# A change to a kernel

A Trainium2 kernel in raw Bass. Each change is traced through the code before it is run; then its result is given, and at the end why.

## The inputs

From the reference program:

~~~python
kernel_name = 'mk_gnn_resnorm_d4_gnn_r16_52c12a'
~~~

The reference program's inputs, by name, type and shape:

~~~text
x: float32 [6250, 32]
src: int32 [200000]
dst: int32 [200000]
edge_attr_16: float32 [200000, 16]
edge_attr_2: float32 [200000, 2]
edge_attr_32: float32 [200000, 32]
L0_gnn_eps: float32 [1]
L1_gnn_beta: float32 [1]
L2_gnn_weight: float32 [25, 32, 32]
L2_gnn_root_weight: float32 [32, 32]
L2_gnn_bias: float32 [32]
L3_gnn_edge_W: float32 [5, 16, 8]
L3_gnn_edge_b: float32 [5, 8]
L3_gnn_pre_W: float32 [5, 4, 24, 8]
L3_gnn_pre_b: float32 [5, 4, 8]
L3_gnn_post_W: float32 [5, 4, 32, 8]
L3_gnn_post_b: float32 [5, 4, 8]
L3_gnn_lin_W: float32 [5, 32, 32]
L3_gnn_lin_b: float32 [5, 32]
~~~

## The kernel

This version passes the check below. Parts that the changes do not touch are left out, as marked.

~~~python
from contextlib import ExitStack
import concourse.bass as bass
from concourse import mybir
F32 = mybir.dt.float32
I32 = mybir.dt.int32
BF16 = mybir.dt.bfloat16
F16 = mybir.dt.float16
ALU = mybir.AluOpType
ACT = mybir.ActivationFunctionType
AXX = mybir.AxisListType.X
NN = 6250
NC = 49
NP = 128 * NC
E = 200000
J = 1568
NE = 128 * J
C = 56
NCH = J // C
H = 14
NG = J // H
GR = 7
NGR = NC // GR
# ... lines 23 to 29 stand in the diff
C1 = 28
N1 = J // C1
class Chain:
    def __init__(self, sem):
        self.sem, self.n = sem, 0
    def up(self, instruction):
        self.n += 1
        return self.n
class Named:
    def __init__(self, make, tag, names, ended=()):
        self.sems, self.base = {}, {}
        free = list(ended)
        for n in names.split():
            self.sems[n], self.base[n] = free.pop(0) if free else (make(f"{tag}_{n}"), 0)
    def __getitem__(self, name):
        return self.sems[name]
    def at(self, name, value):
        return self.sems[name], self.base[name] + value
    def over(self, **ended):
        return [(self.sems[n], self.base[n] + v) for n, v in ended.items()]
def program(nc, x, src, dst, ea16, ea2, ea32, eps, beta, w2, root2, bias2,
            eW, eb, pW, pb, poW, pob, lW, lb, out):
    ctx = ExitStack()
    with ctx:
        ctx.enter_context(nc.allow_non_contiguous_dma(reason="small weights, flags and index rows"))
        def sem(name):
            return ctx.enter_context(nc.semaphore(name))
        def dram(name, shape, dt=F32):
            return nc.dram_tensor(name, shape, dt, kind="Internal").ap()
        def sb(st, name, shape, dt=F32):
            return st.enter_context(nc.sbuf_tensor(name, shape, dt))
# ... lines 61 to 65 left out
        AT = dram("AT", [16 * J, 128])
# ... lines 67 to 74 left out
        W1 = dram("W1", [NE + 16, 34])
        W2 = dram("W2", [NE + 16, 32])
        W3 = dram("W3", [NE + 16, 64])
# ... lines 78 to 84 stand in the diff
        iot = sb(ctx, "iot", [128, 128], BF16)
        ioti = sb(ctx, "ioti", [128, 128], I32)
        iotp = sb(ctx, "iotp", [128, 1])
# ... lines 88 to 104 left out
        cs = sb(ctx, "cnts", [128, NC])
# ... lines 106 to 113 left out
        ramp = sb(ctx, "ramp", [128, PG])
        bigs = sb(ctx, "bigs", [128, 2])
        class Ones:
            def __init__(self, st_, tag, full):
                self.AL = [sb(st_, tag + f"AL{i}", [128, H, 128], BF16) for i in range(2)]
                self.AH = [sb(st_, tag + f"AH{i}", [128, H, NC], BF16) for i in range(2)]
                self.ex = sb(st_, tag + "ex", [128, NC + 1])
# ... lines 121 to 129 stand in the diff
            o_pl = sb(ph, "opl", [128, 1], I32)
            o_kf = sb(ph, "okf", [128, J])
            o_pf = sb(ph, "opf", [128, 1])
            o_vi = sb(ph, "ovi", [128, J])
            o_vs = sb(ph, "ovs", [128, 2])
        with ExitStack() as ph:
            a_pos = sb(ph, "posd", [128, J], I32)
            with ExitStack() as ph2:
                a_Ki = sb(ph2, "aKi", [128, J], I32)
                a_lo = sb(ph2, "alo", [128, J])
                a_lob = sb(ph2, "alob", [128, J], BF16)
                a_hib = sb(ph2, "ahib", [128, J], BF16)
                AO_ = Ones(ph2, "a", True)
# ... lines 143 to 157 left out
        stb = sb(ctx, "stb", [128, 4, NC])
# ... lines 159 to 164 left out
        CO = sb(ctx, "co", [128, 5, 32])
        rc = sb(ctx, "rc", [128, NC])
        has = sb(ctx, "has", [128, NC])
# ... lines 168 to 174 stand in the diff
        lobd = sb(l0, "lobd", [128, J], BF16)
        hibd = sb(l0, "hibd", [128, J], BF16)
        BD = Ones(l0, "bd", False)
        G0 = [sb(l0, f"l0g{i}", [128, C, 32]) for i in range(2)]
        with ExitStack() as ph:
            k_ki = sb(ph, "ki", [128, J], I32)
            k_kf = sb(ph, "kf", [128, J])
            k_lo = sb(ph, "klo", [128, J])
            k_q = sb(ph, "kq", [128, J])
            k_pli = sb(ph, "pli", [128, 1], I32)
# ... lines 185 to 191 stand in the diff
                self.wn = sb(st_, tag + "wn", [64, 128])
                self.cn = sb(st_, tag + "cn", [64, 128])
                self.row = sb(st_, tag + "row", [128, 64])
                self.row2 = sb(st_, tag + "row2", [128, 64])
        with ExitStack() as ph:
# ... lines 197 to 200 left out
            F0 = Fix(ph, "f0")
        l0.close()
        with ExitStack() as ph:
# ... lines 204 to 210 left out
            M1 = sb(ph, "l1m", [128, J + 1])
            ev = sb(ph, "l1e", [128, C1])
# ... lines 213 to 247 left out
        with ExitStack() as ph:
# ... lines 249 to 262 left out
            on = sb(ph, "l2n", [128, C1, 2])
            O2 = [sb(ph, f"l2o{i}", [128, C1, 32]) for i in range(2)]
# ... lines 265 to 291 stand in the diff
        s_pads, s_zeroed = sem("pad_rows_stored"), sem("starts_zeroed")
        od = Named(sem, "order", "vec keys sum")
        met, met_sort = sem("all_met"), sem("all_met_in_sort")
        RANK = ("split oh used cnted base first p_oh at m1 hist cs csr lk red lb0 lb1 rows_t rows_c rows_w0 rows_w1")
        ra, rb, rd = Named(sem, "sorted", RANK), Named(sem, "bysrc", RANK), Named(sem, "bydst", "oh used cnted base first")
        def ranked(r):
            return r.over(split=1, oh=NG, used=NG, cnted=2, base=1, first=1, p_oh=NG, at=NG, m1=NG, hist=J + 1, cs=J,
                          csr=J, lk=NG, red=2 * NG, lb0=8 * NG, lb1=8 * NG, rows_t=13, rows_c=13, rows_w0=112,
                          rows_w1=96)
        sk = Named(sem, "sortkeys", "keys vec")
        so = Named(sem, "reorder", "pl0 pl1 packed ql0 ql1 unpacked qs0 qs1", ranked(ra))
        ss = Named(sem, "scattered", "sc0 sc1")
        sg = Named(sem, "seg", "vec keys pe pt out")
        sh = Named(sem, "segsrc", "vec keys pe pt out", sg.over(vec=2, keys=32, pe=1, pt=2, out=1))
        s_srcs, s_xin = sem("srcs_here"), sem("x_here")
        vec = sem("vector_chain")
        f_ = Named(sem, "fix", "row lastT carry carryT new back")
        ngs = [sem(f"node_rows_{g}") for g in range(NGR)]
        s_np = sem("node_places")
        ln = Named(sem, "norm", "var root")
        z0 = Named(sem, "l0", "g0 g1 e0 e1 added relu mask scan lay o0 o1")
        z1 = Named(sem, "l1", "sq root tab hat tabd hatd g0 g1 g2 k0 starts s0 s1 fill score ev em prod scan o0 o1 "
                              "cells celld sent0 sent1 row lastT fa fea fb feb carry carryT ma mea fixed")
        w3 = Named(sem, "w3", "zero loaded mm made", rd.over(oh=NG, used=NG, cnted=2, base=1))
# ... lines 316 to 322 stand in the diff
                   + z1.over(root=2, tab=2, hat=1, tabd=16, hatd=16, s0=16 * 28, s1=16 * 28, fill=N1, score=2 * N1,
                             ev=N1, em=N1, prod=N1, scan=N1, o0=16 * 28, o1=16 * 28, cells=16, celld=512,
# ... lines 325 to 345 left out
        def consts_v(e, vc):
# ... lines 347 to 354 left out
            vc.up(e.tensor_copy(iotP, ioti[:, :]).then_inc(vec, 1))
# ... lines 356 to 398 left out
            e.tensor_copy(o_kf[:, :], o_ki[:, :]).then_inc(od["vec"], 1)
            e.tensor_copy(o_pf[:, :], o_pl[:, :]).then_inc(od["vec"], 1)
            e.wait_ge(od["vec"], 3)
            e.tensor_tensor(o_vi[:, 1:J], o_kf[:, 1:J], o_kf[:, 0:J - 1], ALU.is_lt).then_inc(od["vec"], 1)
            e.tensor_tensor(o_vi[:, 0:1], o_kf[:, 0:1], o_pf[:, :], ALU.is_lt).then_inc(od["vec"], 1)
            e.wait_ge(od["vec"], 5)
            e.tensor_reduce(o_vs[:, 0:1], o_vi[:, :], AXX, ALU.add).then_inc(od["vec"], 1)
            e.memset(o_vs[:, 1:2], 1.0).then_inc(od["vec"], 1)
            e.wait_ge(od["sum"], 1)
            e.tensor_scalar(flag[:, :], ps[0][0:1, 0:1], 1.0, None, ALU.min).then_inc(od["vec"], 1)
# ... lines 409 to 411 left out
        def split_key_v(e, vc, Kf, rk, ti, lo, lob, hib, signal):
            a = vc.up(e.tensor_scalar(ti[:, :], Kf[:, :], 1.0 / 49, 0.5 / 49, ALU.mult, ALU.add).then_inc(vc.sem, 1))
            e.wait_ge(vc.sem, a)
            a = vc.up(e.tensor_copy(lo[:, :], ti[:, :]).then_inc(vc.sem, 1))
            e.wait_ge(vc.sem, a)
            a = vc.up(e.scalar_tensor_tensor(out=rk[:, :], in0=lo[:, :], scalar=-49.0, in1=Kf[:, :],
                                             op0=ALU.mult, op1=ALU.add).then_inc(vc.sem, 1))
            e.wait_ge(vc.sem, a)
            a = vc.up(e.tensor_scalar(Kf[:, :], rk[:, :], 0.0, None, ALU.is_lt).then_inc(vc.sem, 1))
            e.wait_ge(vc.sem, a)
            vc.up(e.tensor_tensor(lo[:, :], lo[:, :], Kf[:, :], ALU.subtract).then_inc(vc.sem, 1))
            a = vc.up(e.scalar_tensor_tensor(out=hib[:, :], in0=Kf[:, :], scalar=49.0, in1=rk[:, :],
                                             op0=ALU.mult, op1=ALU.add).then_inc(vc.sem, 1))
            e.wait_ge(vc.sem, a)
            e.tensor_copy(lob[:, :], lo[:, :]).then_inc(signal, 1)
        def rows_t(e, r, lo, ready=1):
            e.wait_ge(r["split"], ready)
            for i in range(13):
                w = min(128, J - 128 * i)
                if i >= 2:
                    e.wait_ge(r["rows_c"], i - 1)
                e.transpose(ps[i % 2][0:w, 0:128], lo[:, 128 * i:128 * i + w], ident[:, :]).then_inc(r["rows_t"], 1)
# ... lines 434 to 445 left out
        def one_hots_v(e, b, g, lob, hib, signal):
# ... lines 447 to 449 left out
            e.tensor_tensor(b.AL[s][:, :, :], iotP[:, None, :].to_broadcast([128, H, 128]),
                            lob[:, g * H:(g + 1) * H, None].to_broadcast([128, H, 128]),
                            ALU.is_equal).then_inc(signal, 1)
        def histogram_v(e, vc, r, b, lob, hib, cnt_t, first_t, bank, bank2):
# ... lines 454 to 459 left out
            e.wait_ge(r["used"], NG)
            e.tensor_copy(cnt_t[:, :], ps[bank][:, 0:NC]).then_inc(r["cnted"], 1)
# ... lines 462 to 471 left out
        def histogram_t(e, r, b, bank, bank2):
            for g in range(NG):
                s = g % 2
                e.wait_ge(r["oh"], g + 1)
                for j in range(H):
                    i = e.matmul(ps[bank][:, 0:NC], b.AL[s][:, j, :], b.AH[s][:, j, :],
                                 start=(g == 0 and j == 0), stop=(g == NG - 1 and j == H - 1))
                i.then_inc(r["used"], 1)
                if g < NG - 1:
                    yield
# ... lines 482 to 488 stand in the diff
                for k in range(2):
                    bk = lbanks[2 * s + k]
                    a = vc.up(e.tensor_tensor(b.pr[:, :, :], ps[bk][:, 0:7 * NC].rearrange("p (a b) -> p a b", a=7),
                                              b.AH[s][:, 7 * k:7 * k + 7, :], ALU.mult).then_inc(vc.sem, 1))
                    e.wait_ge(vc.sem, a)
                    with nc.allow_low_precision(reason="integers under 2**24"):
                        e.tensor_reduce(pos[:, g * H + 7 * k:g * H + 7 * k + 7], b.pr[:, :, :], AXX,
                                        ALU.add).then_inc(r["red"], 1)
                    e.wait_ge(r["red"], 2 * g + k + 1)
            for g in range(NG):
                s = g % 2
                one_hots_v(e, b, g, lob, hib, r["p_oh"])
# ... lines 501 to 511 stand in the diff
            sums(NG - 1)
        def places_t(e, r, b, first_t, bank, lbanks):
            e.wait_ge(r["first"], 1)
            e.matmul(ps[bank][:, 0:NC], ident[:, :], first_t[:, :], start=True, stop=False,
                     skip_group_check=True).then_inc(r["hist"], 1)
            for g in range(NG):
                s = g % 2
                e.wait_ge(r["p_oh"], g + 1)
                for j in range(H):
                    i = g * H + j
                    bk = lbanks[2 * s + j // 7]
                    o = NC * (j % 7)
                    e.wait_ge(r["cs"], i + 1)
                    e.matmul(ps[bank][:, 0:NC], b.AL[s][:, j, :], b.AH[s][:, j, :], start=False, stop=False,
                             skip_group_check=True).then_inc(r["hist"], 1)
                    if j == 0:
# ... lines 528 to 534 stand in the diff
                    m = e.matmul(ps[bk][:, o:o + NC], b.M1[s][:, j, :], b.AH[s][:, j, :], start=False, stop=True,
                                 skip_group_check=True)
                m.then_inc(r["lk"], 1)
                yield
        def places_s(e, r, b, bank):
            for g in range(NG):
# ... lines 541 to 549 stand in the diff
                s = g % 2
                if g == 0:
                    e.wait_ge(r["rows_w0"], 16 * 7)
                    e.wait_ge(r["rows_w1"], 16 * 6)
                if g >= 2:
                    e.wait_ge(r["m1"], g - 1)
                e.dma_start(b.LB[s][:, :, :], KT[g * H:(g + 1) * H, :].rearrange("(o j) p -> o j p", o=1)
                            .to_broadcast([128, H, 128])).then_inc(r[f"lb{s}"], 16)
                yield
        def run(steps):
            for _ in steps:
                pass
# ... lines 562 to 565 left out
        def sort_v(e):
            vc = Chain(sk["vec"])
            e.wait_ge(*sk.at("keys", 16))
            a = vc.up(e.tensor_copy(a_Kf[:, :], a_Ki[:, :]).then_inc(vc.sem, 1))
            e.wait_ge(vc.sem, a)
# ... lines 571 to 577 stand in the diff
                e.wait_ge(*so.at(f"pl{s}", 16 * 5 * (c // 2 + 1)))
                if c >= 2:
# ... lines 580 to 598 left out
        def sort_t(e):
# ... lines 600 to 602 left out
            e.wait_ge(ra["lk"], NG)
            meet_sort(e, 0)
            meet_sort(e, 1)
        def sort_s(e):
            rows_s(e, ra, a_ktb)
            run(places_s(e, ra, AO_, 2))
            e.wait_ge(ra["cs"], J)
# ... lines 610 to 714 left out
        def dst_segments_sp(e):
            e.dma_start(k_ki[:, :], dkeys).then_inc(sg["keys"], 16)
# ... lines 717 to 719 left out
        def dst_segments_v(e, vc):
            e.memset(k_pli[:, :], -1).then_inc(sg["vec"], 1)
            e.wait_ge(*sg.at("keys", 32))
            vc.up(e.tensor_copy(k_kf[:, :], k_ki[:, :]).then_inc(vec, 1))
            vc.up(e.tensor_copy(k_plf[:, :], k_pli[:, :]).then_inc(vec, 1))
            a = vc.up(e.tensor_copy(k0i[:, :], k_ki[:, 0:1]).then_inc(vec, 1))
            e.wait_ge(vec, a)
            segments_v(e, vc, sg, k_kf, k_plf, m01, mneg, pe, feq, contT, wT, k_q, segf)
            e.wait_ge(*sg.at("out", 1))
            split_key_v(e, vc, k_kf, k_q, k_ki, k_lo, lobd, hibd, sg["vec"])
            e.wait_ge(*sg.at("vec", 2))
# ... lines 731 to 737 stand in the diff
        def node_view(t):
            return t.rearrange("(p c) f -> p c f", p=128)
        def layernorm_v(e, vc, y, o, c0, c1, k, signal):
# ... lines 741 to 758 left out
            e.tensor_tensor(ov, yv, var[:, :, None].to_broadcast([128, n, 32]), ALU.mult).then_inc(signal, 1)
# ... lines 760 to 767 left out
        def fix_g_row(e, F, table, width, feq_t, k):
            e.indirect_dma_start(F.row[:, 0:width], None, table,
                                 bass.IndirectOffsetOnAxis(ap=feq_t[:, 0:1], axis=0)).then_inc(f_["row"], 16)
        def fix_g_back(e, F, table, width, feq_t, k):
            e.wait_ge(f_["new"], k + 1)
            e.indirect_dma_start(table, bass.IndirectOffsetOnAxis(ap=feq_t[:, 0:1], axis=0),
                                 F.row2[:, 0:width], None).then_inc(f_["back"], 16)
            e.wait_ge(f_["back"], 16 * (k + 1))
        def fix_t(e, F, lastcol, width, k):
            e.transpose(ps[6][0:width, 0:128], lastcol, ident[:, :]).then_inc(f_["lastT"], 1)
            e.wait_ge(f_["carry"], k + 1)
            e.transpose(ps[7][:, 0:width], F.cTr[0:width, :], ident[0:width, 0:width]).then_inc(f_["carryT"], 1)
        def fix_v(e, vc, F, width, kind, cT, wTt, k):
            b = vc.up(e.tensor_scalar(F.wn[:, :], wTt[:, :], -1.0, BIG, ALU.add, ALU.mult).then_inc(vec, 1))
            b = vc.up(e.tensor_scalar(F.cn[:, :], cT[:, :], -1.0, BIG, ALU.add, ALU.mult).then_inc(vec, 1))
            m = vc.up(e.memset(F.cTr[:, :], 0.0).then_inc(vec, 1))
            e.wait_ge(f_["lastT"], k + 1)
            a = vc.up(e.tensor_copy(F.eT[0:width, :], ps[6][0:width, 0:128]).then_inc(vec, 1))
            e.wait_ge(vec, a)
            for f0, f1, mx in kind:
                if mx:
                    m = vc.up(e.memset(F.cTr[f0:f1, 0:1], -BIG).then_inc(vec, 1))
# ... lines 790 to 794 left out
                c = vc.up(e.tensor_tensor(F.cTr[f0:f1, 1:128], F.sT[f0:f1, 0:127],
                                          (F.cn if mx else cT)[f0:f1, 1:128],
# ... lines 797 to 800 left out
            e.wait_ge(f_["row"], 16 * (k + 1))
            for f0, f1, mx in kind:
                c = vc.up(e.tensor_tensor(F.row2[:, f0:f1], F.row[:, f0:f1], ps[7][:, f0:f1],
                                          ALU.max if mx else ALU.add).then_inc(vec, 1))
            e.wait_ge(vec, c)
# ... lines 806 to 812 stand in the diff
        def rank_src_s(e):
            for _ in range(NG):
                yield
            yield from places_s(e, rb, B, 2)
        def rank_src_sp(e):
            for _ in range(NG):
                yield
            yield from places_sp(e, rb, B)
        def count_dst_v(e, vc):
            yield from histogram_v(e, vc, rd, BD, lobd, hibd, cnt, first, 3, 7)
# ... lines 823 to 839 left out
        def layer0_g(e):
# ... lines 841 to 843 left out
            e.wait_ge(z0["o0"], 16 * (NCH // 2))
# ... lines 845 to 871 left out
        def layer0_s(e, src_steps):
            def lay(c):
                e.wait_ge(z0["scan"], c + 1)
                if c >= 2:
                    e.wait_ge(z0[f"o{c % 2}"], 16 * (c // 2))
                e.copy(O0[c % 2][:, :, :], OF0[:, :, 1:C + 1].rearrange("p f j -> p j f")).then_inc(z0["lay"], 1)
# ... lines 878 to 891 left out
        def layer0_v(e, vc, src_steps, dst_steps):
            def scan(c):
                e.wait_ge(z0["mask"], c + 1)
                e.wait_ge(z0["relu"], c + 1)
                if c:
                    e.wait_ge(z0["lay"], c)
                    a_ = vc.up(e.tensor_copy(V0[:, :, 0], OF0[:, :, C]).then_inc(vec, 1))
                    e.wait_ge(vec, a_)
                e.tensor_tensor_scan(OF0.rearrange("p f j -> p (f j)"),
                                     MR0.rearrange("p f j -> p (f j)"),
                                     V0.rearrange("p f j -> p (f j)"), 0.0, ALU.mult,
                                     ALU.add).then_inc(z0["scan"], 1)
# ... lines 904 to 1249 left out
        def turn_t(e):
            for c in range(NCH):
                e.wait_ge(kg[f"e{c % 2}"], 16 * (c // 2 + 1))
                for k in range(7):
                    if c and k in (0, 4):
                        e.wait_ge(kg["c"], 2 * c - 1 + k // 4)
                    x_ = e.transpose(ps[k // 4][:, 128 * (k % 4):128 * (k % 4) + 128],
# ... lines 1257 to 1360 left out
        def edges2_v(e, vc):
# ... lines 1362 to 1370 left out
            for c in range(N1):
# ... lines 1372 to 1391 left out
                if c:
                    e.wait_ge(*z2.at("scan", c))
# ... lines 1394 to 1396 left out
                i.then_inc(z2["scan"], 1)
            e.wait_ge(*z2.at("scan", N1))
            fix_v(e, vc, F2, 32, [(0, 32, False)], cTs, wTs, 1)
            a = vc.up(e.tensor_scalar(stb[:, 0, :], cs[:, :], 1.0, None, ALU.max).then_inc(vec, 1))
            e.wait_ge(vec, a)
            a = vc.up(e.reciprocal(stb[:, 0, :], stb[:, 0, :]).then_inc(vec, 1))
# ... lines 1403 to 1416 left out
        def layer3_g(e):
            for l in range(5):
                e.wait_ge(*z3.at("tq", 16 * NGR * (l + 1)))
                for c in range(NCH):
# ... lines 1421 to 1427 stand in the diff
                e.wait_ge(*z3.at("o0", 16 * (l + 1) * NCH // 2))
                e.wait_ge(*z3.at("o1", 16 * (l + 1) * NCH // 2))
                fix_g_row(e, F3, W3, 64, feq, 2 + l)
                fix_g_back(e, F3, W3, 64, feq, 2 + l)
                node_gather_g(e, O3[0][:, 0:NC, :], W3, lastq)
        def layer3_sp(e):
            def products(l, g):
                e.wait_ge(*z3.at("qn", NGR * l + g + 1))
                e.dma_start(node_view(TQ)[:, GR * g:GR * g + GR, :], QN[:, GR * g:GR * g + GR, :]).then_inc(z3["tq"], 16)
            def keys(m):
                j = C * (m // NB3 % NCH) + C - KP + SB * (m % NB3)
                if m >= 2:
                    e.wait_ge(*z3.at("oh", m - 1))
                e.dma_start(KB[m % 2][:, :], KG[j:j + SB, :].rearrange("(o j) p -> o (j p)", o=1).to_broadcast(
                    [128, 128 * SB])).then_inc(z3[f"kb{m % 2}"], 16)
            def load(i):
                if i >= 2:
                    e.wait_ge(*z3.at("mm", 4 * (i - 1)))
                b = 7 * (i % NCH)
                e.dma_start(ET[i % 2][:, :, :], AT.rearrange("(b r) p -> r b p", r=128)[:, b:b + 7, :]).then_inc(
                    z3[f"e{i % 2}"], 16)
            def store(i):
                e.wait_ge(*z3.at("lay", 2 * i + 2))
                e.dma_start(slots(W3, i % NCH * C, C), O3[i % 2][:, :, :]).then_inc(z3[f"o{i % 2}"], 16)
# ... lines 1452 to 1456 left out
            for l in range(5):
                for c in range(NCH):
                    i = l * NCH + c
                    if i + 1 < ALL3:
                        load(i + 1)
# ... lines 1462 to 1469 stand in the diff
                        products(l + 1, g)
                    else:
# ... lines 1472 to 1482 left out
        def layer3_t(e):
            def products(l, g):
                c0, s, k = GR * g, g % 2, NGR * l + g
                e.wait_ge(*z3.at("xc", k + 1))
                if k:
                    e.wait_ge(*z3.at("qn", k))
# ... lines 1489 to 1495 left out
                for c in range(GR):
                    if c in (0, 4):
                        e.wait_ge(*z3.at("xts", 2 * k + (1 if c == 0 else 2)))
                    i = e.matmul(ps[5][:, 64 * c:64 * c + 64], XT[s][:, c, :], BPQ[:, l, :], start=True, stop=True)
                i.then_inc(z3["pq"], 1)
            def pick(r):
                m, c = r // SB, r % SB
# ... lines 1503 to 1509 stand in the diff
                x_.then_inc(z3["pk"], 1)
            def mix(l, i, d):
# ... lines 1512 to 1514 left out
                if m:
                    e.wait_ge(*z3.at("eev", m))
                for k in range(2 * d, min(2 * d + 2, 7)):
                    x_ = e.matmul(ps[3][:, 256 * (k % 2):256 * (k % 2) + 256], ET[i % 2][:, k, :],
                                  WR[:, l, :, :].rearrange("p a b -> p (a b)"), start=True, stop=True)
                x_.then_inc(z3["mm"], 1)
            for g in range(NGR):
                products(0, g)
            for l in range(5):
                e.wait_ge(*z3.at("xts", 2 * NGR * (l + 1)))
                e.wait_ge(*z3.at("qn", NGR * (l + 1)))
                for c in range(NCH):
                    i = l * NCH + c
                    if c == 0:
                        e.wait_ge(*z3.at("parts", l + 1))
                    for k in range(KP):
                        pick(KP * i + k)
                        if k in (10, 15, 17, 19):
                            mix(l, i, (10, 15, 17, 19).index(k))
                i = (l + 1) * NCH
# ... lines 1535 to 1542 stand in the diff
                    if q:
                        e.wait_ge(*z3.at("zts", 2 * q))
                    for c in range(GR):
                        k = c // 4
                        m = e.transpose(ps[k][:, (c % 4) * 128:(c % 4) * 128 + 128], Z[s][:, c, :], ident[:, :])
                        if c == 3:
                            m.then_inc(z3["zt"], 1)
                    m.then_inc(z3["zt"], 1)
                    if q:
                        e.wait_ge(*z3.at("masks", q))
                    for c in range(GR):
                        if c in (0, 4):
                            e.wait_ge(*z3.at("zts", 2 * q + (1 if c == 0 else 2)))
# ... lines 1556 to 1559 left out
        def layer3_s(e):
            def products(l, g):
# ... lines 1562 to 1565 left out
                e.copy(XT[s][:, 0:4, :], ps[3][0:32, 0:512].rearrange("p (a b) -> p a b", a=4)).then_inc(z3["xts"], 1)
                e.wait_ge(*z3.at("xt", 2 * k + 2))
                e.copy(XT[s][:, 4:7, :], ps[4][0:32, 0:384].rearrange("p (a b) -> p a b", a=3)).then_inc(z3["xts"], 1)
            def masks(i, step):
                row = m01[:, None, i % NCH * C:(i % NCH + 1) * C].to_broadcast([128, 32, C])
                if i:
                    e.wait_ge(*z3.at("scan", 4 * (i - 1) + 2 * step + 2))
                if step:
                    e.activation(MR[1][:, :, 1:C + 1], row, ACT.Identity, bias=bigs[:, 1:2],
                                 scale=BIG).then_inc(z3["mr"], 1)
                else:
                    e.copy(MR[0][:, :, 1:C + 1], row).then_inc(z3["mr"], 1)
            def lay(i, step):
                e.wait_ge(*z3.at("scan", 4 * i + 2 * step + 2))
                if i >= 2 and step == 0:
# ... lines 1581 to 1596 stand in the diff
            masks(0, 0)
            masks(0, 1)
# ... lines 1599 to 1618 stand in the diff
                    if l < 4:
                        masks(i + 1, step)
                for g in range(NGR):
                    s, q = g % 2, NGR * l + g
                    e.wait_ge(*z3.at("zt", 2 * q + 1))
                    if q >= 2:
                        e.wait_ge(*z3.at("nmm", q - 1))
                    e.copy(ZT[s][:, 0:4, :], ps[0][:, 0:512].rearrange("p (a b) -> p a b", a=4)).then_inc(z3["zts"], 1)
                    e.wait_ge(*z3.at("zt", 2 * q + 2))
                    e.copy(ZT[s][:, 4:7, :], ps[1][:, 0:384].rearrange("p (a b) -> p a b", a=3)).then_inc(z3["zts"], 1)
# ... lines 1629 to 1632 left out
        def layer3_v(e, vc):
            Zb = O3[0][:, 0:NC, :]
            def products(l, g):
# ... lines 1636 to 1639 left out
                if l:
                    e.wait_ge(*z3.at("tq", 16 * NGR * l))
                e.tensor_tensor(QN[:, c0:c0 + GR, :], pv[:, :, 32:64], C0[:, l, None, :].to_broadcast([128, GR, 32]),
# ... lines 1643 to 1649 stand in the diff
                a = vc.up(e.tensor_copy(QS[:, :, :, 0, :], by_group(QN)).then_inc(vec, 1))
                e.wait_ge(vec, a)
                a = vc.up(e.tensor_tensor(by_group(QR[0]), by_group(QN), QS[:, :, :, 0, :],
# ... lines 1653 to 1659 left out
                e.tensor_copy(QS[:, :, :, 2, :], by_group(QR[1])).then_inc(z3["parts"], 1)
            def one_hots(m, groups):
                if m == NB3 * ALL3:
                    return
                if groups[0] == 0:
                    e.wait_ge(*z3.at(f"kb{m % 2}", 16 * (m // 2 + 1)))
                    if m >= 2:
                        e.wait_ge(*z3.at("pk", SB * (m - 1)))
                for g in groups:
                    x_ = e.tensor_scalar(OH[m % 2][:, g, :], KB[m % 2][:, :], ramp[:, g:g + 1], None, ALU.is_equal)
                if groups[-1] == PG - 1:
# ... lines 1671 to 1714 stand in the diff
                                     psv[:, x0:x1], 0.0, op0, op1).then_inc(z3["scan"], 1)
# ... lines 1716 to 1728 stand in the diff
            for g in range(NGR):
                c0 = GR * g
                e.tensor_copy(XC[:, c0:c0 + GR, :], X[:, c0:c0 + GR, :]).then_inc(z3["xc"], 1)
            one_hots(0, range(PG))
# ... lines 1733 to 1735 left out
            for l in range(5):
                parts(l)
                for c in range(NCH):
                    i = l * NCH + c
                    for k in range(KP):
# ... lines 1741 to 1766 stand in the diff
                    w, zs = [128, GR, 32], Z[s]
                    if q >= 2:
                        e.wait_ge(*z3.at("zt", 2 * (q - 1)))
                    vc.up(e.tensor_copy(zs[:, :, 0:32], XC[:, c0:c1, :]).then_inc(vec, 1))
                    a = vc.up(e.tensor_tensor(nd[:, c0:c1, :], PN[:, c0:c1, :], cnt[:, c0:c1, None].to_broadcast(w),
# ... lines 1772 to 1784 left out
                    e.tensor_tensor(nd[:, c0:c1, :], ps[2][:, 0:32 * GR].rearrange("p (a b) -> p a b", b=32),
                                    CO[:, l, None, :].to_broadcast(w), ALU.add).then_inc(z3["masks"], 1)
                    e.wait_ge(*z3.at("masks", q + 1))
# ... lines 1788 to 1890 left out
        def tensor(e):
            order_t(e)
            with e.If(unordered(e)):
# ... lines 1894 to 1900 stand in the diff
            layer0_t(e, src_steps, dst_steps)
            e.wait_ge(f_["carryT"], 1)
# ... lines 1903 to 1908 left out
            rows_t(e, kg, q_kf, 2)
# ... lines 1910 to 1913 left out
            e.wait_ge(*z2.at("mm", 4 * NC))
# ... lines 1915 to 1962 left out
~~~

## The check

Each version is built for the chip and then run in the instruction-level simulator with its race detector on. The run must end, and the outputs must be finite and agree with the reference within bounds. A version can fail by a data race, a semaphore race, a deadlock, NaN or inf, wrong values, a read of memory that it has not written, or a refusal by the build. The simulator fills memory that was never written with NaN and refuses most reads of bytes that still belong to an earlier tile.

## Change 1, to the kernel above

~~~diff
--- before.py
+++ after.py
@@ -23,7 +23,7 @@
 PG = 10
 PH = 5
 KP = 20
-SB = 5
+SB = 10
 NB3 = KP // SB
 ALL3 = 5 * NCH
 BIG = 3.0e38
@@ -78,7 +78,7 @@
         ps = [ctx.enter_context(nc.psum_tensor(f"ps{i}", [128, 512], F32)) for i in range(4)]
         psv = ctx.enter_context(nc.psum_tensor("psv", [128, 2048], F32))
         ps += [psv[:, 512 * i:512 * i + 512] for i in range(4)]
-        iotP, triP = ps[6][:, 256:384], ps[6][:, 384:512]
+        iotP, triP, loP = ps[6][:, 256:384], ps[6][:, 384:512], ps[6][:, 0:18 * H]
         ident = sb(ctx, "ident", [128, 128])
         slt = sb(ctx, "slt", [128, 128])
         trib = sb(ctx, "trib", [128, 128], BF16)
@@ -121,9 +121,10 @@
                 self.rs = sb(st_, tag + "rs", [128, 2])
                 if full:
                     self.AT = [sb(st_, tag + f"AT{i}", [128, H, 128]) for i in range(2)]
+                    self.EQ = sb(st_, tag + "EQ", [128, H, 128], BF16)
                     self.M1 = [sb(st_, tag + f"M1{i}", [128, H, 128], BF16) for i in range(2)]
                     self.LB = [sb(st_, tag + f"LB{i}", [128, H, 128], BF16) for i in range(2)]
-                    self.Cs = [sb(st_, tag + f"Cs{i}", [128, NC]) for i in range(2)]
+                    self.Cs = sb(st_, tag + "Cs", [128, 8, NC])
                     self.pr = sb(st_, tag + "pr", [128, 7, NC])
         with ExitStack() as ph:
             o_ki = sb(ph, "oki", [128, J], I32)
@@ -168,7 +169,6 @@
         early, bgs, l0 = ExitStack(), ExitStack(), ExitStack()
         p4 = sb(early, "p4", [128, J, 4], I32)
         poss = sb(early, "poss", [128, J], I32)
-        lofs = sb(bgs, "lofs", [128, J])
         lobs = sb(bgs, "lobs", [128, J], BF16)
         hibs = sb(bgs, "hibs", [128, J], BF16)
         B = Ones(bgs, "b", True)
@@ -185,7 +185,11 @@
             k_plf = sb(ph, "plf", [128, 1])
             k_ktb = [sb(ph, f"ksktb{i}", [128, 128], BF16) for i in range(2)]
         class Fix:
-            def __init__(self, st_, tag):
+            def __init__(self, st_, tag, room=None):
+                if room is not None:
+                    self.eT, self.sT, self.cTr, self.wn, self.cn = (room[0:64, 128 * i:128 * i + 128] for i in range(5))
+                    self.row, self.row2 = room[:, 640:704], room[:, 704:768]
+                    return
                 self.eT = sb(st_, tag + "eT", [64, 128])
                 self.sT = sb(st_, tag + "sT", [64, 128])
                 self.cTr = sb(st_, tag + "cT", [64, 128])
@@ -265,27 +269,27 @@
             F2 = Fix(ph, "f2")
         with ExitStack() as ph:
             XC = sb(ph, "xc", [128, NC, 32])
-            QN = sb(ph, "qn", [128, PG * PH, 32])
             PN = RX
             G3 = [sb(ph, f"l3g{i}", [128, C, 32]) for i in range(2)]
             ET = [sb(ph, f"l3t{i}", [128, 7, 128]) for i in range(2)]
             V3 = psv[:, 0:32 * (C + 1)].rearrange("p (f j) -> p f j", j=C + 1)
             OF = [sb(ph, f"l3of{i}", [128, 32, C + 1]) for i in range(2)]
-            MR = [sb(ph, f"l3mr{i}", [128, 32, C + 1]) for i in range(2)]
+            MR = [sb(ph, f"l3mr{i}", [128, 32, C + 1], BF16) for i in range(2)]
             O3 = [sb(ph, f"l3o{i}", [128, C, 64]) for i in range(2)]
             Z, ZT = ([t_[:, :, :].rearrange("p a b -> p (a b)")[:, 896 * i:896 * i + 896].rearrange(
                 "p (a b) -> p a b", b=128) for i in range(2)] for t_ in G3)
-            XT = [OF[i][0:32, :, :].rearrange("p a b -> p (a b)")[:, 0:896].rearrange("p (a b) -> p a b", b=128)
-                  for i in range(2)]
+            XT = [OF[0][0:32, :, :].rearrange("p a b -> p (a b)")[:, 896 * i:896 * i + 896].rearrange(
+                "p (a b) -> p a b", b=128) for i in range(2)]
+            QN = OF[1][:, :, :].rearrange("p a b -> p (a b)")[:, 0:PG * PH * 32].rearrange("p (a b) -> p a b", b=32)
             QR = [O3[1][:, 0:50, :].rearrange("p a b -> p (a b)")[:, 1600 * i:1600 * i + 1600].rearrange(
                 "p (a b) -> p a b", b=32) for i in range(2)]
             QS = sb(ph, "qs", [128, PG, 32, 3, PH], BF16)
             KB = [sb(ph, f"kb{i}", [128, SB * 128], F16) for i in range(2)]
             OH = [sb(ph, f"oh{i}", [128, PG, SB * 128], BF16) for i in range(2)]
-            M5 = [sb(ph, f"m5{i}", [128, KP, PH]) for i in range(2)]
-            PA = [sb(ph, f"pa{i}", [128, 32 * 3, PH]) for i in range(2)]
-            PT = [sb(ph, f"pt{i}", [128, 32 * 3, PH]) for i in range(2)]
-            F3 = Fix(ph, "f3")
+            M5 = [stb[:, :, :].rearrange("p a b -> p (a b)")[:, 50 * i:50 * i + 50].bitcast(BF16).rearrange(
+                "p (a b) -> p a b", b=PH) for i in range(2)]
+            PT = [sb(ph, f"pt{i}", [128, 32 * 3, PH]) for i in range(3)]
+            F3 = Fix(ph, "f3", OF[0][:, :, :].rearrange("p a b -> p (a b)"))
         s_const = sem("const_made")
         s_dst, s_src, s_x = sem("dst_loaded"), sem("src_loaded"), sem("x_loaded")
         s_a32, s_a16, s_a2 = sem("a32_loaded"), sem("a16_loaded"), sem("a2_loaded")
@@ -316,7 +320,7 @@
         z2 = Named(sem, "l2", "g0 g1 g2 w xt xtv mm evs evv y0 y1 rmm rx t4 prod scan o0 o1",
                    z1.over(g0=16 * C1 * 19, g1=16 * C1 * 19, g2=16 * C1 * 18) + ranked(rb))
         kg = Named(sem, "pickkeys", "split rows_t rows_c rows_w0 rows_w1 e0 e1 t c w0 w1")
-        z3 = Named(sem, "l3", "g0 g1 e0 e1 oh ev eva red m5 add scan lay o0 o1 kb0 kb1 tq out qn parts pk mm eev mr z zt zts "
+        z3 = Named(sem, "l3", "g0 g1 e0 e1 oh ev red m5 add scan lay o0 o1 kb0 kb1 tq out qn parts pk mm eev mr z zt zts "
                               "nmm masks xc xt xts pq",
                    z0.over(g0=16 * C * 14, g1=16 * C * 14, e0=16 * 14, e1=16 * 14, added=NCH, relu=NCH, mask=NCH, scan=NCH,
                            lay=NCH, o0=16 * 14, o1=16 * 14)
@@ -482,7 +486,7 @@
             e.wait_ge(r["cnted"], 2)
             e.matmul(ps[bank2][:, 0:1], slt[:, :], b.ex[:, NC:NC + 1], start=True, stop=True).then_inc(r["base"], 1)
             yield
-        def places_v(e, vc, r, b, lof, lob, hib, pos, lbanks):
+        def places_v(e, vc, r, b, lob, hib, pos, lbanks):
             def sums(g):
                 s = g % 2
                 e.wait_ge(r["lk"], g + 1)
@@ -501,11 +505,18 @@
                 e.wait_ge(r[f"lb{s}"], 16 * (g // 2 + 1))
                 e.tensor_scalar(b.AT[s][:, :, :], b.LB[s][:, :, :], iotp[:, 0:1], None,
                                 ALU.is_equal).then_inc(r["at"], 1)
-                for j in range(H):
-                    x_ = e.scalar_tensor_tensor(out=b.M1[s][:, j, :], in0=b.LB[s][:, j, :],
-                                                scalar=lof[:, g * H + j:g * H + j + 1], in1=triP,
-                                                op0=ALU.is_equal, op1=ALU.mult)
-                x_.then_inc(r["m1"], 1)
+                if g:
+                    e.wait_ge(r["m1"], g)
+                if g % 18 == 0:
+                    w = min(18, NG - g) * H
+                    a = vc.up(e.tensor_copy(loP[:, 0:w], lob[:, g * H:g * H + w]).then_inc(vc.sem, 1))
+                    e.wait_ge(vc.sem, a)
+                a = vc.up(e.tensor_tensor(b.EQ[:, :, :], b.LB[s][:, :, :],
+                                          loP[:, g % 18 * H:(g % 18 + 1) * H, None].to_broadcast([128, H, 128]),
+                                          ALU.is_equal).then_inc(vc.sem, 1))
+                e.wait_ge(vc.sem, a)
+                e.tensor_tensor(b.M1[s][:, :, :], b.EQ[:, :, :], triP[:, None, :].to_broadcast([128, H, 128]),
+                                ALU.mult).then_inc(r["m1"], 1)
                 if g:
                     sums(g - 1)
                 yield
@@ -528,7 +539,7 @@
                         e.wait_ge(r["at"], g + 1)
                     if g >= 2:
                         e.wait_ge(r["red"], 2 * (g - 2) + j // 7 + 1)
-                    e.matmul(ps[bk][:, o:o + NC], b.AT[s][:, j, :], b.Cs[i % 2][:, :], start=True, stop=False,
+                    e.matmul(ps[bk][:, o:o + NC], b.AT[s][:, j, :], b.Cs[:, i % 8, :], start=True, stop=False,
                              skip_group_check=True).then_inc(r["csr"], 1)
                     if j == 0:
                         e.wait_ge(r["m1"], g + 1)
@@ -541,9 +552,9 @@
                 for j in range(H):
                     i = g * H + j
                     e.wait_ge(r["hist"], i + 1)
-                    if i >= 2:
-                        e.wait_ge(r["csr"], i - 1)
-                    e.copy(b.Cs[i % 2][:, :], ps[bank][:, 0:NC]).then_inc(r["cs"], 1)
+                    if i >= 8 and i % 4 == 0:
+                        e.wait_ge(r["csr"], i - 4)
+                    e.copy(b.Cs[:, i % 8, :], ps[bank][:, 0:NC]).then_inc(r["cs"], 1)
                 yield
         def places_sp(e, r, b):
             for g in range(NG):
@@ -571,7 +582,7 @@
             split_key_v(e, vc, a_Kf, a_rk, a_Ki, a_lo, a_lob, a_hib, ra["split"])
             e.wait_ge(ra["split"], 1)
             run(histogram_v(e, vc, ra, AO_, a_lob, a_hib, cnt, first, 2, 7))
-            run(places_v(e, vc, ra, AO_, a_lo, a_lob, a_hib, a_pos, (4, 5, 0, 1)))
+            run(places_v(e, vc, ra, AO_, a_lob, a_hib, a_pos, (4, 5, 0, 1)))
             meet_sort(e, 0)
             for c in range(NCH):
                 s = c % 2
@@ -731,7 +742,7 @@
             e.wait_ge(s_srcs, 16)
             a = vc.up(e.tensor_copy(k_kf[:, :], srcs[:, :]).then_inc(vec, 1))
             e.wait_ge(vec, a)
-            split_key_v(e, vc, k_kf, k_q, k_ki, lofs, lobs, hibs, rb["split"])
+            split_key_v(e, vc, k_kf, k_q, k_ki, k_lo, lobs, hibs, rb["split"])
             e.wait_ge(rb["split"], 1)
         def slots(t, j0, n):
             return t[0:NE, :].rearrange("(p j) f -> p j f", p=128)[:, j0:j0 + n, :]
@@ -806,7 +817,7 @@
             e.sem_inc(f_["new"], 1)
         def rank_src_v(e, vc):
             yield from histogram_v(e, vc, rb, B, lobs, hibs, cs, firsts, 2, 7)
-            yield from places_v(e, vc, rb, B, lofs, lobs, hibs, poss, (4, 5, 0, 1))
+            yield from places_v(e, vc, rb, B, lobs, hibs, poss, (4, 5, 0, 1))
         def rank_src_t(e):
             yield from histogram_t(e, rb, B, 2, 7)
             yield from places_t(e, rb, B, firsts, 2, (4, 5, 0, 1))
@@ -1421,7 +1432,7 @@
                     i = l * NCH + c
                     s = i % 2
                     if i >= 2:
-                        e.wait_ge(*z3.at("add", 4 * (i - 1)))
+                        e.wait_ge(*z3.at("add", 2 * (i - 1)))
                     for j in range(C - KP):
                         e.indirect_dma_start(G3[s][:, j, :], None, TQ, bass.IndirectOffsetOnAxis(
                             ap=srcs[:, c * C + j:c * C + j + 1], axis=0)).then_inc(z3[f"g{s}"], 16)
@@ -1462,8 +1473,8 @@
                     for b in range(NB3):
                         if NB3 * i + b + 2 < NB3 * ALL3:
                             keys(NB3 * i + b + 2)
-                        if c and b == 2:
-                            store(i - 1)
+                    if c:
+                        store(i - 1)
                 store(l * NCH + NCH - 1)
                 for g in range(NGR):
                     if l < 4:
@@ -1503,7 +1514,7 @@
                 if c == 0:
                     e.wait_ge(*z3.at("oh", m + 1))
                 if r >= 3:
-                    e.wait_ge(*(z3.at("eva", (r - 3) // 4 + 1) if r % 4 == 2 else z3.at("ev", r - 2 - (r - 2) // 4)))
+                    e.wait_ge(*z3.at("red", r - 2))
                 for g in range(PG):
                     x_ = e.matmul(ps[r % 3][:, 0:480], OH[m % 2][:, g, 128 * c:128 * c + 128],
                                   QS[:, g, :, :, :].rearrange("p f s h -> p (f s h)"), start=g == 0, stop=g == PG - 1)
@@ -1535,8 +1546,7 @@
                 e.wait_ge(*z3.at("lay", 2 * i))
                 e.wait_ge(*z3.at("eev", 4 * i))
                 fix_t(e, F3, O3[(i - 1) % 2][:, C - 1, :], 64, 2 + l)
-                e.wait_ge(*z3.at("ev", KP * i * 3 // 4))
-                e.wait_ge(*z3.at("eva", KP * i // 4))
+                e.wait_ge(*z3.at("red", KP * i))
                 for g in range(NGR):
                     s, q = g % 2, NGR * l + g
                     e.wait_ge(*z3.at("z", q + 1))
@@ -1581,16 +1591,6 @@
                     e.wait_ge(*z3.at(f"o{i % 2}", 16 * (i // 2)))
                 e.copy(O3[i % 2][:, :, 32 * step:32 * step + 32],
                        OF[step][:, :, 1:C + 1].rearrange("p f j -> p j f")).then_inc(z3["lay"], 1)
-            def by_h(r):
-                c, n = r % KP, r // 4
-                e.wait_ge(*z3.at("pk", r + 1))
-                if n >= 2:
-                    e.wait_ge(*z3.at("red", r - 7))
-                e.wait_ge(*z3.at("m5", r // KP + 1))
-                for h in range(PH):
-                    x_ = e.activation(PA[n % 2][:, :, h], ps[r % 3][:, 0:480].rearrange("p (a h) -> p a h", h=PH)[:, :, h],
-                                      ACT.Copy, scale=M5[r // KP % 2][:, c, h:h + 1])
-                x_.then_inc(z3["eva"], 1)
             for g in range(NGR):
                 products(0, g)
             e.wait_ge(*z3.at("mr", 1))
@@ -1599,20 +1599,17 @@
             for l in range(5):
                 for c in range(NCH):
                     i = l * NCH + c
-                    for k in range(KP):
-                        if k % 4 == 3:
-                            by_h(KP * i + k)
-                        if c and k in (8, 13):
-                            lay(i - 1, k // 13)
-                            masks(i, k // 13)
-                        if k >= 15 and k % 2 or k == 14:
-                            d = 0 if k == 14 else (k - 13) // 2
-                            e.wait_ge(*z3.at("mm", 4 * i + d + 1))
-                            if i:
-                                e.wait_ge(*z3.at("scan", 4 * i))
-                            w = 16 if d < 3 else 8
-                            e.copy(V3[:, :, 16 * d + 1:16 * d + w + 1].rearrange("p f j -> p j f"),
-                                   ps[3][:, 0:32 * w].rearrange("p (a b) -> p a b", b=32)).then_inc(z3["eev"], 1)
+                    if c:
+                        for step in range(2):
+                            lay(i - 1, step)
+                            masks(i, step)
+                    for d in range(4):
+                        e.wait_ge(*z3.at("mm", 4 * i + d + 1))
+                        if i and d == 0:
+                            e.wait_ge(*z3.at("scan", 4 * i))
+                        w = 16 if d < 3 else 8
+                        e.copy(V3[:, :, 16 * d + 1:16 * d + w + 1].rearrange("p f j -> p j f"),
+                               ps[3][:, 0:32 * w].rearrange("p (a b) -> p a b", b=32)).then_inc(z3["eev"], 1)
                 i = (l + 1) * NCH - 1
                 for step in range(2):
                     lay(i, step)
@@ -1643,7 +1640,9 @@
                                 ALU.add).then_inc(z3["qn"], 1)
             def parts(l):
                 def by_group(t_):
-                    return t_[:, :, :].rearrange("p (g h) f -> p g f h", g=PG)
+                    return t_.rearrange("p (g h) f -> p g f h", g=PG)
+                z_ = vc.up(e.memset(QN[:, NC:PG * PH, :], 0.0).then_inc(vec, 1))
+                e.wait_ge(vec, z_)
                 e.wait_ge(*z3.at("qn", NGR * (l + 1)))
                 if l:
                     e.wait_ge(*z3.at("pk", KP * l * NCH))
@@ -1671,44 +1670,38 @@
                     x_.then_inc(z3["oh"], 1)
             def by_h(r):
                 e.wait_ge(*z3.at("pk", r + 1))
-                n = r - r // 4
-                if n >= 2:
-                    e.wait_ge(*z3.at("red", r - 1 - (r % 4 < 2)))
-                e.tensor_tensor(PT[n % 2][:, :, :], ps[r % 3][:, 0:480].rearrange("p (a h) -> p a h", h=PH),
+                e.tensor_tensor(PT[r % 3][:, :, :], ps[r % 3][:, 0:480].rearrange("p (a h) -> p a h", h=PH),
                                 M5[r // KP % 2][:, r % KP, None, :].to_broadcast([128, 96, PH]),
                                 ALU.mult).then_inc(z3["ev"], 1)
             def together(r):
-                if r % 4 == 3:
-                    e.wait_ge(*z3.at("eva", r // 4 + 1))
-                    p = PA[r // 4 % 2]
-                else:
-                    e.wait_ge(*z3.at("ev", r + 1 - r // 4))
-                    p = PT[(r - r // 4) % 2]
-                e.tensor_reduce(G3[r // KP % 2][:, C - KP + r % KP, :], p[:, :, :].rearrange(
+                e.wait_ge(*z3.at("ev", r + 1))
+                e.tensor_reduce(G3[r // KP % 2][:, C - KP + r % KP, :], PT[r % 3][:, :, :].rearrange(
                     "p (f s) h -> p f (s h)", s=3), AXX, ALU.add).then_inc(z3["red"], 1)
             def add(i, d):
-                w = 16 if d < 3 else 8
                 if d == 0:
                     e.wait_ge(*z3.at("red", KP * (i + 1)))
                     e.wait_ge(*z3.at(f"g{i % 2}", 16 * (C - KP) * (i // 2 + 1)))
-                e.wait_ge(*z3.at("eev", 4 * i + 4))
-                v = V3[:, :, 16 * d + 1:16 * d + w + 1]
-                e.tensor_tensor(v, v, G3[i % 2][:, 16 * d:16 * d + w, :].rearrange("p j f -> p f j"),
+                    e.wait_ge(*z3.at("eev", 4 * i + 4))
+                v = V3[:, :, 28 * d + 1:28 * d + 29]
+                e.tensor_tensor(v, v, G3[i % 2][:, 28 * d:28 * d + 28, :].rearrange("p j f -> p f j"),
                                 ALU.add).then_inc(z3["add"], 1)
-            def scan(i, step, half):
-                op0, op1 = ((ALU.mult, ALU.add), (ALU.add, ALU.max))[step]
-                f0, k = 16 * half, 4 * i + 2 * step + half
-                if k:
-                    e.wait_ge(*z3.at("scan", k))
+            def lead(i, step):
+                if i:
+                    e.wait_ge(*z3.at("scan", 4 * i + 2 * step))
                 if i % NCH:
-                    a = vc.up(e.tensor_copy(V3[:, f0:f0 + 16, 0], OF[step][:, f0:f0 + 16, C]).then_inc(vec, 1))
+                    a_ = vc.up(e.tensor_copy(V3[:, :, 0], OF[step][:, :, C]).then_inc(vec, 1))
                 else:
-                    a = vc.up(e.memset(V3[:, f0:f0 + 16, 0], -BIG if step else 0.0).then_inc(vec, 1))
-                e.wait_ge(vec, a)
-                e.wait_ge(*z3.at("add", 4 * i + 4))
+                    a_ = vc.up(e.memset(V3[:, :, 0], -BIG if step else 0.0).then_inc(vec, 1))
+                e.wait_ge(vec, a_)
+                e.wait_ge(*z3.at("add", 2 * i + 2))
                 e.wait_ge(*z3.at("mr", 2 * i + step + 2))
                 if i:
                     e.wait_ge(*z3.at("lay", 2 * i + step - 1))
+            def scan(i, step, half):
+                op0, op1 = ((ALU.mult, ALU.add), (ALU.add, ALU.max))[step]
+                f0 = 16 * half
+                if half == 0:
+                    lead(i, step)
                 x0, x1 = (C + 1) * f0, (C + 1) * (f0 + 16)
                 e.tensor_tensor_scan(OF[step][:, :, :].rearrange("p f j -> p (f j)")[:, x0:x1],
                                      MR[step][:, :, :].rearrange("p f j -> p (f j)")[:, x0:x1],
@@ -1716,13 +1709,11 @@
             def which(i):
                 j0 = i % NCH * C + C - KP
                 if i >= 2:
-                    e.wait_ge(*z3.at("eva", KP // 4 * (i - 1)))
-                    e.wait_ge(*z3.at("ev", KP * 3 // 4 * (i - 1)))
+                    e.wait_ge(*z3.at("ev", KP * (i - 1)))
                 e.tensor_tensor(M5[i % 2][:, :, :], hpb[:, j0:j0 + KP, None].to_broadcast([128, KP, PH]),
                                 iot[:, None, 0:PH].to_broadcast([128, KP, PH]), ALU.is_equal).then_inc(z3["m5"], 1)
             a = vc.up(e.memset(MR[0][:, :, 0], 0.0).then_inc(vec, 1))
             b = vc.up(e.memset(MR[1][:, :, 0], -BIG).then_inc(vec, 1))
-            vc.up(e.memset(QN[:, NC:PG * PH, :], 0.0).then_inc(vec, 1))
             vc.up(e.memset(bigs[:, 1:2], -BIG).then_inc(vec, 1))
             e.wait_ge(vec, vc.n)
             e.sem_inc(z3["mr"], 1)
@@ -1741,26 +1732,25 @@
                         r = KP * i + k
                         if k == 0:
                             e.wait_ge(*z3.at("m5", i + 1))
-                        if k % 4 != 3:
-                            by_h(r)
+                        by_h(r)
                         if k:
                             together(r - 1)
-                        if k % SB < 4:
-                            one_hots(r // SB + 1, ((0, 1, 2), (3, 4, 5), (6, 7), (8, 9))[k % SB])
-                        if c and 2 <= k < 6:
-                            add(i - 1, k - 2)
-                        if c and k in (7, 8, 11, 12):
-                            scan(i - 1, k // 11, int(k in (8, 12)))
+                        one_hots(r // SB + 1, (k % SB,))
+                        if c and k in (2, 4):
+                            add(i - 1, k // 4)
+                        if c and k in (6, 8, 11, 13):
+                            scan(i - 1, k // 11, int(k in (8, 13)))
                         if k == 16 and i + 1 < ALL3:
                             which(i + 1)
                     together(KP * i + KP - 1)
                 i = (l + 1) * NCH - 1
-                for d in range(4):
+                for d in range(2):
                     add(i, d)
                 for step in range(2):
                     scan(i, step, 0)
                     scan(i, step, 1)
                 e.wait_ge(*z3.at("scan", 4 * i + 4))
+                e.wait_ge(*z3.at("lay", 2 * i + 2))
                 fix_v(e, vc, F3, 64, [(0, 32, False), (32, 64, True)], contT, wT, 2 + l)
                 for g in range(NGR):
                     c0, c1, s, q = GR * g, GR * g + GR, g % 2, NGR * l + g
@@ -1894,7 +1884,7 @@
                 sort_t(e)
                 sort_end(e)
             segments_t(e, sg, pe)
-            rows_t(e, rb, lofs)
+            rows_t(e, rb, k_lo)
             e.wait_ge(rb["rows_t"], 13)
             meet(e, 1)
             src_steps, dst_steps = rank_src_t(e), count_dst_t(e)
~~~

### Trace

1. Inventory in diff order.
- `SB` 5 to 10, so `NB3` = 2.
- `loP` = `ps[6][:, 0:252]`.
- `Ones`: new `EQ`, `Cs` with 8 slots.
- `lofs` removed.
- `Fix` may live in a `room`.
- Layer 3 buffers: `QN` in `OF[1]`, `XT` and `F3` in `OF[0]`, `MR` bf16, `M5` in `stb`, `PT` x3, `PA` gone.
- `z3` loses `eva`.
- `places_v` forms M1 in two ops; `places_t` and `places_s` use 8 slots.
- Calls lose `lof`; the second `split_key_v` uses `k_lo`.
- Layer 3: two adds per chunk, store moved, pick waits on `red`, scalar loop reordered, `parts` memset, new `by_h`, `together`, `lead`, `scan`, `which`, and a `lay` wait before `fix_v`.
- `rows_t(e, rb, k_lo)`.

2. loP. Columns 0:252 do not touch `iotP` (256:384) or `triP`. NG = 112. At g=0 and g=18 the width is 252; at g=108 it is min(18,4)*14 = 56. The last index in a block is 17*14+14 = 252. Is it overwritten under a reader? At g=18, EQ of g=17 was already awaited through `e.wait_ge(vc.sem, a)`. The copy into PSUM writes fp32. EQ reads LB (SBUF) and loP (PSUM); M1 reads EQ (SBUF) and triP (PSUM). The Trainium skill's PSUM page allows one PSUM tensor input for VectorE, and each has one. `fix_t` writes bank 6 too, but PE's last `places_t` step waits `m1` at 112, after the last EQ and M1.

3. EQ and LB. EQ has one copy; `if g: e.wait_ge(r["m1"], g)` covers M1(g-1) reading it. M1[s] and AT[s] are reused after `sums(g-2)` waited `lk` g-1. The LB reload waits `m1` g-1, and M1(g-2) follows EQ(g-2). `m1` still rises once per g, so `m1=NG` in `ranked` holds.

4. Cs. Slot i%8 needs csr >= i-7. At i=8 the wait is csr >= 4, covering i=8..11 (needs 1..4). At i=12 it is 8; at i=1564 it is 1560, covering 1567's need of 1560. Can it hang? At i=8, hist >= 9 comes after csr matmul 6, so csr is already 7. The last wait is met. The copy still waits hist i+1, and PE waits cs i+1 before writing the bank again.

5. k_lo. The dst split ended with `lobd` made from it, awaited by `sg` vec 2. The src split then rewrites it, and `rows_t` waits `split` 1. Its stack closes before later tensors, but PE waits `rows_t` 13 and then `meet(e, 1)`. Closed.

6. OF[0] as XT and F3. XT covers 0:1792 of 1824 columns. F3 covers 0:768. `fix_v` writes wn first, and the new wait `lay` 2*i+2 puts it behind scalar's last read of OF. The gather into `F.row` waits o0 and o1, whose stores wait `lay`. XT for l+1 follows the node gather, which follows `f_["back"]` on gpsimd; eT and cTr have been read by then. The next scan on OF[0] follows `qn`, which follows PE's reads of XT.

7. OF[1] as QN. 50*32 = 1600 <= 1824. The pad is memset in each `parts` and awaited, after `lay`. Does the first scan of a layer overwrite QN while the TQ DMA reads it? `add` d=0 waits `g`, and those gathers wait `tq` 16*NGR*(l+1). Closed.

8. Picks. pick(r) waits red r-2, so together(r-3) has ended, hence by_h(r-3) has read ps[r%3]. by_h(r) waits pk r+1, which carries the same fact for PT[r%3]. r=3: red 1. r=20: red 18. together(r-3) is issued before by_h(r), so red r-2 is always reachable.

9. One-hots with SB=10. k=0..9 of chunk i makes groups 0..9 of m=2i+1, k=10..19 of m=2i+2. `oh` rises at k=9 and 19. pick(20i+10) waits oh 2i+2, reached at k=9. Group 0 waits pk 10(m-1): 20i at k=0 and 20i+10 at k=10, both already passed. SP issues keys(2i+2) after oh 2i+1 and keys(2i+3) after oh 2i+2; the second is needed in chunk i+1. The store then waits lay 2i, reached after the scans at k=6..13. No cycle.

10. Scalar and V3. Chunk i: lay(i-1), masks(i), then four eev copies, the first behind scan 4i. PE's mix(i,1) at k=15 waits for the first copy, which needs only the scans issued through vector k=13, fed by picks up to 13. add(i-1,0) waits eev 4i, made in scalar chunk i-1. mr: lead(i,step) wants 2i+step+2, from one initial increment and masks(i,step). lay 2i+step-1 is lay(i-1,step). Adds of 28+28 cover columns 1..56; gpsimd waits add 2(i-1), which is chunk i-2 finished.

11. lead has `if i:`. At i=0, step=1 the former scan wait is gone. Does the memset of `V3[:, :, 0]` run over scan(0,0,1), issued at k=8 of chunk 1? At k=11 by_h(31) waits pk 32; pick(31) waits red 29, raised by together(28), issued at k=9 after that scan. VectorE's queue is strict FIFO by the Trainium skill's PSUM page, so a later completion covers the scan. Closed. scan half 1 needs nothing more than lead's waits.

12. MR bf16 holds 0, 1 and about -3e38, below bf16's maximum; row 1 gives BIG-BIG = 0 before rounding. A finite state plus the mask still loses to V. M5 is 0/1: 50 floats become 100 bf16 = 20*5. `which(i+1)` runs at k=16 before the node phase, so a write of stb in lines 1772-1784 would spoil M5[0]; those lines are left out, and the printed node lines do not use stb.

13. z3 without `eva` shifts names over ended semaphores, but each carries its base. No printed line still names `eva` or `PA`.

14. Space, layer 3: OH +25600, KB +2560, PT +1920; MR -7296, QN -6400, PA -3840, F3 -3072, M5 -800: +8672 bytes. The phase's own tensors come to 150016 bytes against about 212992; the long-lived total cannot be formed. The sort phase grows 4760, the src set shrinks 1512.

15. Weighing. No printed line gives a certain fault. The riskiest new access is the memset in lead(0,1), closed by red 29 through pk 32; next is F3 and XT sharing OF[0], closed by the `lay` wait and the gather chain. Residual doubt lies in stb's hidden users and in SBUF room. The forecast is a pass.

Verdict before the run: it passes the check (chance of passing: 72 in 100).

### Result

The version passed the check. It also gave the right result on a Trainium2 chip.

## Why change 1 passed

A near version failed with a data race:

~~~text
RaceCondition: Single-core race (core 0)
WRITE(l3of0) without proper synchronization with prior op READ(l3of0) which is Activation instruction #2460, but this WRITE is only synchronized with Activation instructions through #2459.
Prior Instruction I-11974 : ACT TensorCopy wait:S[l1_tab]>=210 out=[dt.float32@l3o1_set:[[3584, 128], [64, 56], [1, 32]]] in=[dt.float32@l3of0_set+1:[[1824, 128], [1, 56], [57, 32]]]  update:S[l0_o1]++1
[cut]
~~~

From that version to this one:

~~~diff
--- before.py
+++ after.py
@@ -1751,4 +1751,5 @@
                     scan(i, step, 1)
                 e.wait_ge(*z3.at("scan", 4 * i + 4))
+                e.wait_ge(*z3.at("lay", 2 * i + 2))
                 fix_v(e, vc, F3, 64, [(0, 32, False), (32, 64, True)], contT, wT, 2 + l)
                 for g in range(NGR):
~~~

The easiest place to break is the end of a layer. Hunk 6 puts `F3` in the room of `OF[0]`. By hunk 5, `wn` is `room[0:64, 384:512]`, and `fix_v` writes it first. ScalarE's closing `lay(i, 0)` still reads `OF[step][:, :, 1:C + 1]`. `lay` starts once half-way through the last scans (`scan` at `4 * i + 2`), so VectorE's wait on `scan` at `4 * i + 4` says nothing about that read.

The line that keeps it right is `e.wait_ge(*z3.at("lay", 2 * i + 2))`, standing before `fix_v`. Both `lay` copies of the last chunk have then completed.

The near version lacks only that line. Its message names a READ of l3of0+1, pattern [1, 56], [57, 32], going into l3o1. That is `lay` with step 0 on an odd chunk, and the last chunk of layer 0, 27, is odd. The cut message does not name the writer; likely it is the first write of `F.wn`. Order reached only #2459, likely the fourth `eev` copy, which `add` awaits as `eev` at `4 * i + 4` and which stands just before `lay(i, 0)`.

The rule comes from the message: a write needs a wait that covers the earlier read on another engine. Before the change `F3` had its own tensors, so there was no shared byte to protect.

The trace in hindsight. The forecast was right. Step 6 decided it: it named the `lay` wait as what puts `fix_v` behind ScalarE's last read, which is the fault of the near version. Step 15 ranked the memset of `lead(0, 1)` above it; the chain through pk 32 and red 29 recounts correctly. The result settles the doubts left in step 12 (stb's hidden node-phase users) and step 14 (the long-lived space total). Steps 6 and 7 also leaned on left-out lines for the products of the next layer, and step 12 on lines 1772-1784.

To carry over. When a scratch area is moved into a buffer that another engine reads at the end of a phase, check that the first scratch write waits on that reader's completion. A wait on the buffer's producer is not enough.
